# A change to a kernel

A Trainium2 kernel in raw Bass. Each change is traced through the code before it is run; then its result is given, and at the end why.

## The inputs

From the reference program:

~~~python
kernel_name = 'mk_seq_postln_d1_jaxref_r8_0b10b1'
~~~

The reference program's inputs, by name, type and shape:

~~~text
L0_attn_x: float32 [4, 1024, 128]
L0_attn_W_qkv: float32 [128, 3072]
L0_attn_W_f: float32 [64, 64]
L0_attn_b_f: float32 [64]
L0_attn_W_out: float32 [1024, 128]
L0_attn_b_out: float32 [128]
L0_ffn_W_exp: float32 [128, 512]
L0_ffn_b_exp: float32 [512]
L0_ffn_up_weights: float32 [9, 256, 2, 2]
L0_ffn_up_bias: float32 [512]
L0_ffn_down_weights: float32 [9, 256, 2, 2]
L0_ffn_W_con: float32 [512, 128]
L0_ffn_b_con: float32 [128]
L0_ffn_down_bias: float32 [128]
~~~

## The kernel

This version passes the check below. Parts that the changes do not touch are left out, as marked.

~~~python
import concourse.bass as bass
from concourse import mybir
from contextlib import ExitStack
def postln_linear_attention_butterfly_ffn_kernel(
    nc: bass.Bass,
    x: bass.AP,
    W_qkv: bass.AP,
    W_f: bass.AP,
    b_f: bass.AP,
    W_out: bass.AP,
    b_out: bass.AP,
    W_exp: bass.AP,
# ... lines 13 to 20 left out
):
# ... lines 22 to 25 left out
    BATCH, N, C = x.shape
    D = W_f.shape[0]
    HD = W_out.shape[0]
    HID = W_exp.shape[1]
    STAGES = up_weights.shape[0]
    PAIRS = HD // 128
    TILES = N // 128
    CH = 512
    CHUNKS = N // CH
    STEPS = CHUNKS * PAIRS
    QUADS = CH // 128
    QT = N // 4
    HT = HID // 128
    ALLCH = BATCH * CHUNKS
# ... lines 40 to 43 left out
    out_view = out.rearrange("b (h t p) c -> (b h) p t c", p=128, h=CHUNKS)
    ctx = ExitStack()
    with ctx:
# ... lines 47 to 59 left out
        wdn_h = sb("wdn_h", [128, HT, 128], fp32r)
        wdn_l = sb("wdn_l", [128, HT, 128], fp32r)
# ... lines 62 to 74 left out
        bcon_col = sb("bcon_col", [128, 1])
        bdn_raw = sb("bdn_raw", [128, 1])
        bdn_col = sb("bdn_col", [128, 1])
# ... lines 78 to 85 left out
        xT_h = sb("xT_h", [128, N], fp32r)
        xT_l = sb("xT_l", [128, N], fp32r)
        q = sb("q", [128, PAIRS, N])
# ... lines 89 to 93 left out
        ksum_cols = sb("ksum_cols", [128, PAIRS, 32])
        m_h = sb("m_h", [128, PAIRS, C], fp32r)
        m_l = sb("m_l", [128, PAIRS, C], fp32r)
# ... lines 97 to 103 left out
        x1 = sb("x1", [128, QUADS, C])
        x1T = sb("x1T", [128, BATCH * N])
        stats = sb("stats", [128, QUADS, 6])
        mean_var = sb("mean_var", [128, QUADS, 2])
        var_eps = sb("var_eps", [128, QUADS])
        rstd = sb("rstd", [128, QUADS])
        y_up = sb("y_up", [128, HID])
        y_bias = sb("y_bias", [1, HID])
        y_dn = sb("y_dn", [128, HID])
        coef_up = sb("coef_up", [128, 2 * HID])
        coef_dn = sb("coef_dn", [128, 2 * HID])
        term = sb("term", [128, 2, HID])
        bias_term = sb("bias_term", [1, 2, HID])
        coef_scratch = nc.dram_tensor("coef_scratch", [2, STAGES, 2 * HID], fp32, kind="Internal").ap()
        stats2 = sb("stats2", [128, QUADS, 6])
        mean_var2 = sb("mean_var2", [128, QUADS, 2])
        var_eps2 = sb("var_eps2", [128, QUADS])
        rstd2 = sb("rstd2", [128, QUADS])
        q_flat = q[:, :, :].rearrange("p a n -> p (a n)")
        wqkv_raw = q_flat[:, 0:3 * HD]
        wout_diag = q_flat[:, 3 * HD:5 * HD].rearrange("p (a h c) -> p a h c", a=PAIRS, h=2)
        wT = q_flat[:, 5 * HD:8 * HD]
        wcon_raw = attnT[:, :].rearrange("p (a c) -> p a c", a=HT)
        term_dve = [attnT[:, :], x1[:, :, :].rearrange("p t c -> p (t c)")]
        hid = [[k[:, 0, :], k[:, 1, :]], [kx[:, :], k_total[:, :]]]
        hid_h = [[k_h[:, 0, :], k_h[:, 1, :]],
                 [x_h[:, :, :].rearrange("p t c -> p (t c)"), x_l[:, :, :].rearrange("p t c -> p (t c)")]]
        hid_l = [[k_l[:, 0, :], k_l[:, 1, :]],
                 [wk_h[:, :], wk_l[:, :]]]
# ... lines 133 to 139 stand in the diff
        pc = pb("pc", [128, CH])
        pd = pb("pd", [128, CH])
        ring = [pz[:, 0:CH], pz[:, CH:2 * CH], pq[:, 0:CH], pq[:, CH:2 * CH]]
        early_ring = [pz[:, 0:CH], pz[:, CH:2 * CH], pa[:, CH:2 * CH]]
        xT_banks = [pz[:, 0:CH], pd[:, :]]
        s_wqkv = [sem(f"{n}_weights_loaded") for n in ("q", "k", "v")]
# ... lines 146 to 183 left out
        s_q = sem("q_relu")
# ... lines 185 to 209 left out
        s_x1c = sem("x1T_copied")
# ... lines 211 to 216 left out
        s_bc = sem("ffn_biases_done")
# ... lines 218 to 222 left out
        s_fxh = sem("ffn_x_hi")
        s_fxl = sem("ffn_x_lo")
        s_h = sem("hidden_projected")
        s_g = sem("hidden_gelu")
        s_gh = sem("hidden_hi")
        s_glp = sem("hidden_lo_pool")
        s_gld = sem("hidden_lo_dve")
        s_dp = sem("down_projected")
        s_y = sem("yT_done")
        s_yt = sem("y_transposed")
        s_st2 = sem("stats2_done")
# ... lines 234 to 237 left out
        s_out = sem("out_stored")
        HALF_STEPS = STEPS // 2
        HID_POOL = HT - 1
# ... lines 241 to 253 left out
        TURN_SLOT = TILES
        PART_SLOT = FIRST + 2
        PRE = 3
# ... lines 257 to 267 left out
        def _(sp):
            def column(dst, src):
                sp.dma_start(dst, src.rearrange("(p o) -> p o", o=1)).then_inc(s_bias, 16)
            def weights(part):
                cols = slice(part * HD, (part + 1) * HD)
                sp.dma_start(wqkv_raw[:, cols], W_qkv[:, cols]).then_inc(s_wqkv[part], 16)
            weights(1)
            sp.dma_start(xs[:, :, :], xs_view[0, :, :, :]).then_inc(s_xs, 16)
            sp.dma_start(bf_row[:, :], b_f.rearrange("(o n) -> o n", o=1).to_broadcast([128, D])).then_inc(s_bf, 16)
            weights(0)
            for h in range(2):
                sp.dma_start(bf_col[h * D:(h + 1) * D, :], b_f.rearrange("(p o) -> p o", o=1)).then_inc(s_bf, 16)
            weights(2)
            sp.wait_ge(s_zero, 1)
            wo = W_out.rearrange("(a h e) c -> h e a c", h=2, e=D)
            for h in range(2):
                sp.dma_start(wout_diag[h * D:(h + 1) * D, :, h, :], wo[h, :, :, :]).then_inc(s_wout, 16)
            sp.dma_start(y_up[:, :], W_exp).then_inc(s_wffn, 16)
            sp.dma_start(y_bias[:, :], b_exp.rearrange("(a n) -> a n", a=1)).then_inc(s_wffn, 16)
            sp.dma_start(wcon_raw, W_con.rearrange("(a p) c -> p a c", p=128)).then_inc(s_wffn, 16)
            def reorder(way, st):
                w = [up_weights, down_weights][way][st, :, :, :]
                src = w.rearrange("(hi lo) i j -> lo hi (i j)", lo=1 << st)
                dst = coef_scratch[way, st, :].rearrange("(lo hi f) -> lo hi f", lo=1 << st, f=4)
                sp.dma_start(dst, src).then_inc(s_order, 16)
            def load_up(n):
                if n:
                    sp.wait_ge(s_up, 3 * n)
                    sp.wait_ge(s_ub, 3 * n)
                row = coef_scratch[0, n, :].rearrange("(o n) -> o n", o=1)
                sp.dma_start(coef_up[:, :], row.to_broadcast([128, 2 * HID])).then_inc(s_cu, 16)
            def load_down(n):
                if n:
                    sp.wait_ge(s_dn, 3 * n)
                row = coef_scratch[1, STAGES - 1 - n, :].rearrange("(o n) -> o n", o=1)
                sp.dma_start(coef_dn[:, :], row.to_broadcast([128, 2 * HID])).then_inc(s_cd, 16)
            def reorder_steps(first, end):
# ... lines 305 to 307 left out
                sp.wait_ge(s_order, 32 * end)
# ... lines 309 to 315 left out
            column(bcon_col[:, :], b_con)
            column(bdn_raw[:, :], down_bias)
            for i in range(HT):
                column(bup_raw[:, i:i + 1], up_bias[i * 128:(i + 1) * 128])
            sp.dma_start(x_res[:, :, :], xs_view[0, :, :, :]).then_inc(s_xres, 16)
            def load_xs(b):
                sp.wait_ge(s_xTp, CHUNKS * b)
                sp.wait_ge(s_xh, b)
                sp.wait_ge(s_xl, b)
                sp.dma_start(xs[:, :, :], xs_view[b, :, :, :]).then_inc(s_xs, 16)
            load_xs(1)
            for n in range(2, PRE + 1):
                load_up(n)
                load_down(n)
            for b in range(BATCH - 1):
                if b + 2 < BATCH:
                    load_xs(b + 2)
                for n in range(PRE + PER_TURN * b + 1, PRE + PER_TURN * (b + 1) + 1):
                    if n < STAGES:
                        load_down(n)
                        load_up(n)
                    if n == PRE + PER_TURN * b + 1:
                        sp.wait_ge(s_x1p, CHUNKS * (b + 1))
# ... lines 339 to 345 stand in the diff
            g = nc.gpsimd
            g.memset(wf_diag[:, :], 0.0).then_inc(s_wfz, 1)
            g.memset(ident[:, :], 0.0).then_inc(s_const, 1)
            pool.wait_ge(s_const, 1)
            g.affine_select(out=ident[:, :], in_=ident[:, :], compare_op=ALU.not_equal, fill=1.0, base=0,
                            pattern=[[-1, 128]], channel_multiplier=1).then_inc(s_const, 1)
# ... lines 352 to 356 left out
            for part in range(2):
                for half in range(2):
                    rows = head_mask[half * D:(half + 1) * D, :, :]
                    g.affine_select(out=rows, in_=rows, compare_op=ALU.not_equal, fill=1.0,
                                    base=-half - 16 * part, pattern=[[-2, PAIRS], [1, 32]],
                                    channel_multiplier=0).then_inc(s_const, 1)
                    pool.wait_ge(s_const, 4 + 2 * part + half)
            def up_part(n, j):
                w = coef_up[:, :].rearrange("p (j i f) -> p i j f", i=2, f=2)
                y = y_up[:, :].rearrange("p (o j f) -> p o j f", o=1, f=2)
                if j < 2:
                    if j == 0:
                        pool.wait_ge(s_cu, 16 * (n + 1))
                    g.tensor_tensor(term[:, j, :].rearrange("p (i j) -> p i j", i=2), w[:, :, :, j],
                                    y[:, :, :, j].to_broadcast([128, 2, HID // 2]), ALU.mult).then_inc(s_up, 1)
                else:
                    pool.wait_ge(s_up, 3 * n + 2)
                    g.tensor_tensor(y_up[:, :], term[:, 0, :], term[:, 1, :], ALU.add).then_inc(s_up, 1)
# ... lines 375 to 378 left out
            def down_step(n):
                w = coef_dn[:, :].rearrange("p (j i f) -> p i j f", i=2, f=2)
                y = y_dn[:, :].rearrange("p (i j o) -> p i j o", i=2, o=1)
                pool.wait_ge(s_cd, 16 * (n + 1))
                pool.wait_ge(s_dn, 3 * n)
                for i in range(2):
                    g.tensor_tensor(term[:, i, :].rearrange("p (j f) -> p j f", f=2), w[:, i, :, :],
                                    y[:, i, :, :].to_broadcast([128, HID // 2, 2]), ALU.mult).then_inc(s_dn, 1)
                pool.wait_ge(s_dn, 3 * n + 2)
                g.tensor_tensor(y_dn[:, :], term[:, 0, :], term[:, 1, :], ALU.add).then_inc(s_dn, 1)
                pool.wait_ge(s_dn, 3 * n + 3)
# ... lines 390 to 392 left out
            def k_sum(b, s):
# ... lines 394 to 396 left out
                if s == 1:
                    if not isinstance(b, int):
                        pool.wait_ge(s_kcol, b)
                    g.tensor_tensor(k_total[:, :], k[:, 0, :], k[:, 1, :], ALU.add).then_inc(s_ks, 1)
                else:
                    pool.wait_ge(s_ks, b * SUMS + s - 1)
                    g.tensor_tensor(k_total[:, :], k_total[:, :], k[:, s % 2, :], ALU.add).then_inc(s_ks, 1)
            def qn_lo(b, a):
                if a % 2:
                    return
                pool.wait_ge(s_qnh, b * STEPS + a + 1)
                g.tensor_tensor(qn_l[:, a % 4, :], qn[:, a % 2, :], qn_h[:, a % 4, :].bitcast(fp32),
                                ALU.subtract).then_inc(s_qnlp, 1)
            def ln_rstd(c, ve, rs, mv, s_in, s_mid, s_done):
                pool.wait_ge(s_in, QUADS * (c + 1))
                g.tensor_tensor(ve, mv, ln_eps[:, :].to_broadcast([128, QUADS]), ALU.add).then_inc(s_mid, 1)
                pool.wait_ge(s_mid, c + 1)
                g.tensor_tensor(rs, ve, minus_half[:, :].to_broadcast([128, QUADS]), ALU.pow).then_inc(s_done, 1)
            def rstd_1(c):
                ln_rstd(c, var_eps[:, :], rstd[:, :], mean_var[:, :, 1], s_mv, s_ve, s_rs)
            def rstd_2(c):
                ln_rstd(c, var_eps2[:, :], rstd2[:, :], mean_var2[:, :, 1], s_mv2, s_ve2, s_rs2)
            def hidden_lo(c, r, tiles):
                for i in tiles:
                    pool.wait_ge(s_gh, 2 * c + i // 2 + 1)
                    g.tensor_tensor(tile_of(hid_l[r], i), tile_of(hid[r], i), tile_of(hid_h[r], i).bitcast(fp32),
                                    ALU.subtract).then_inc(s_glp, 1)
# ... lines 424 to 426 left out
            parts = [(n, j) for n in range(1, PRE) for j in range(3)]
# ... lines 428 to 431 left out
            with pool.Fori(0, BATCH - 1) as b:
                x_lo(b + 1)
                n = PRE + PER_TURN * b
                for s in range(SLOTS):
# ... lines 436 to 441 left out
                    if s == TURN_SLOT:
                        down_step(n)
                rstd_1(CHUNKS * b)
                up_step(n)
                rstd_1(CHUNKS * b + 1)
                for m in range(1, PER_TURN):
# ... lines 448 to 453 stand in the diff
                    hidden_lo(0, 0, [0, 1])
                if s == 3:
                    hidden_lo(0, 0, [2])
                if s == 4:
                    hidden_lo(1, 1, [0])
                if s == 5:
# ... lines 460 to 467 stand in the diff
            rstd_2(0)
            hidden_lo(2, 0, [2])
            def turn(c, r):
                hidden_lo(c + 1, 1 - r, [0])
                rstd_2(c - 1)
                hidden_lo(c + 1, 1 - r, range(1, HID_POOL))
# ... lines 474 to 480 stand in the diff
        def _(pe):
            t = nc.tensor
            def product(dst, pairs, start, stop):
                for n, (lhsT, rhs) in enumerate(pairs):
                    last = t.matmul(dst, lhsT, rhs, start=start and n == 0, stop=stop and n == len(pairs) - 1)
                return last
            def split(dst, lhs, rhs, start=True, stop=True):
                (lh, ll), (rh, rl) = lhs, rhs
                return product(dst, [(lh, rh), (lh, rl), (ll, rh)], start, stop)
            def transpose_tiles(dst, src):
                for i in range(QUADS):
                    last = t.transpose(dst[:, i * 128:(i + 1) * 128], src(i), ident[:, :])
                return last
# ... lines 494 to 497 left out
            def fold_wf(grp, dst):
                for i in range(4):
                    col = (grp * 4 + i) * 128
                    last = t.matmul(dst[:, i * 128:(i + 1) * 128], wT[:, col:col + 128], wf_diag[:, :],
                                    start=True, stop=True)
                last.then_inc(s_fold, 1)
# ... lines 504 to 507 left out
            def project_k(b, s):
                if s % QUADS == 0:
                    pe.wait_ge(s_xTh, CHUNKS * b + s // QUADS + 1)
                    pe.wait_ge(s_xTl, CHUNKS * b + s // QUADS + 1)
                tok = slice(s * 128, (s + 1) * 128)
                for half in range(2):
                    if s:
                        pe.wait_ge(s_kb, b * 2 * TILES + 2 * (s - 1) + half + 1)
                    cols = slice(half * CH, (half + 1) * CH)
                    split(pz[:, cols], (xT_h[:, tok], xT_l[:, tok]), (wk_h[:, cols], wk_l[:, cols])).then_inc(s_kp, 1)
            def add_kx(b, s):
                pe.wait_ge(s_kh, b * TILES + s + 1)
                pe.wait_ge(s_kl, b * TILES + s + 1)
                if s == 0:
                    pe.wait_ge(s_xh, b + 1)
                    pe.wait_ge(s_xl, b + 1)
                    if not isinstance(b, int):
                        pe.wait_ge(s_ml, b)
                for half in range(2):
                    cols = slice(half * CH, (half + 1) * CH)
                    last = split(pa[:, cols], (x_h[:, s, :], x_l[:, s, :]),
                                 (k_h[:, s % 2, cols], k_l[:, s % 2, cols]), s == 0, s == TILES - 1)
                last.then_inc(s_kxt, 1)
            def project_q(b, i):
                p, c = i // CHUNKS, i % CHUNKS
                if isinstance(b, int):
# ... lines 534 to 536 left out
                    elif i >= 2:
                        pe.wait_ge(s_q, i - 1)
                elif i == 0:
                    pe.wait_ge(s_kb, (b + 1) * 2 * TILES)
                elif i == EARLY_Q:
                    pe.wait_ge(s_qn, b * STEPS)
                elif 2 <= i < EARLY_Q:
                    pe.wait_ge(s_q, b * STEPS + i - 1)
                elif i >= EARLY_Q + 2:
                    pe.wait_ge(s_q, b * STEPS + i - 3)
                cols = slice(c * CH, (c + 1) * CH)
                split(q_bank(b, i), (wq_h[:, p, :], wq_l[:, p, :]), (xT_h[:, cols], xT_l[:, cols])).then_inc(s_qp, 1)
            def ksum(b):
                pe.wait_ge(s_kx, b + 1)
                pe.wait_ge(s_ks, SUMS * (b + 1))
                for p in range(PAIRS):
                    last = t.matmul(pa[:, p:p + 1], k_total[:, p * 128:(p + 1) * 128], ones[:, :],
                                    start=True, stop=True)
                last.then_inc(s_kcol, 1)
            def add_norm(b, p):
                if p == 0:
                    pe.wait_ge(s_kcm, b + 1)
                    if not isinstance(b, int):
                        pe.wait_ge(s_atc, CHUNKS * b)
                pe.wait_ge(s_q, b * STEPS + CHUNKS * (p + 1))
                for j in range(4):
                    last = t.matmul(pc[32 * j:32 * j + 32, 0:QT], ksum_cols[:, p, :],
                                    q[:, p, j * QT:(j + 1) * QT], start=p == 0, stop=p == PAIRS - 1)
                if p == PAIRS - 1:
                    last.then_inc(s_np, 1)
            def head_maps(b):
                pe.wait_ge(s_kx, b + 1)
                for p in range(PAIRS):
                    for h in range(2):
                        last = t.matmul(pa[h * D:(h + 1) * D, p * 128:(p + 1) * 128],
                                        kx[:, (2 * p + h) * D:(2 * p + h + 1) * D], vo[:, 2 * p + h, :],
                                        start=True, stop=True)
                last.then_inc(s_m, 1)
            def spread(b, a):
# ... lines 576 to 578 left out
                if a >= 2:
                    pe.wait_ge(s_qn, b * STEPS + a - 1)
# ... lines 581 to 583 left out
            def add_attn(b, a):
# ... lines 585 to 589 left out
                pe.wait_ge(s_qnh, b * STEPS + a + 1)
                wait_qn_lo(pe, b, a)
                split(pc[:, :], (m_h[:, p, :], m_l[:, p, :]), (qn_h[:, a % 4, :], qn_l[:, a % 4, :]),
                      p == 0, p == PAIRS - 1).then_inc(s_at, 1)
# ... lines 594 to 596 left out
            def transpose_x1(c, dst):
                pe.wait_ge(s_x1, c + 1)
                transpose_tiles(dst, lambda i: x1[:, i, :]).then_inc(s_x1t, 1)
# ... lines 600 to 625 left out
            for n, dst in enumerate([pq[:, 0:CH], pq[:, CH:], pc[:, :], pd[:, :]]):
                for i in range(2):
                    pair = 2 * n + i
                    col = 2 * HD + pair * 128
                    last = t.matmul(dst[:, i * 256:(i + 1) * 256], wT[:, col:col + 128],
                                    wout_diag[:, pair, :, :].rearrange("p h c -> p (h c)"), start=True, stop=True)
                last.then_inc(s_fold, 1)
            for s in range(2, TILES + 2):
# ... lines 634 to 637 left out
                if s == 2:
                    pe.wait_ge(s_wffn, 48)
                    transpose_tiles(pd, lambda i: wcon_raw[:, i, :]).then_inc(s_wct, 1)
                for i in first_q(s)[1:]:
                    project_q(0, i)
            project_q(0, STEPS - 2)
            ksum(0)
            project_q(0, STEPS - 1)
            for p in range(PAIRS - 1):
                add_norm(0, p)
            pe.wait_ge(s_wcc, 1)
            with t.Fori(0, BATCH - 1) as b:
                pe.wait_ge(s_q, b * STEPS + STEPS - 2)
                transpose_x(b + 1, xT_banks)
                add_norm(b, PAIRS - 1)
                head_maps(b)
                for s in range(SLOTS):
                    if s < TILES:
                        project_k(b + 1, s)
                    if s == TURN_SLOT:
                        transpose_attn(CHUNKS * b, pd)
# ... lines 659 to 679 left out
                for i in range(EARLY_Q, STEPS):
                    project_q(b + 1, i)
                    n = i - EARLY_Q
                    if n == 0:
                        transpose_x1(CHUNKS * b, pd)
                    if n == 1:
                        ksum(b + 1)
                    if n == 2:
                        pe.wait_ge(s_x1c, CHUNKS * b + 1)
                        transpose_attn(CHUNKS * b + 1, pd)
                    if n >= 3:
                        add_norm(b + 1, n - 3)
                    if i == STEPS - 2:
# ... lines 693 to 706 stand in the diff
                if i == 0:
                    pe.wait_ge(s_fxh, c + 1)
                    pe.wait_ge(s_fxl, c + 1)
                cols = slice(i * 128, (i + 1) * 128)
                tok = slice(r * CH, (r + 1) * CH)
                split(bank, (wup_h[:, cols], wup_l[:, cols]), (xT_h[:, tok], xT_l[:, tok])).then_inc(s_h, 1)
            def up(c, r):
                for i in range(HT):
                    pe.wait_ge(s_g, HT * (c - 1) + i + 1)
                    up_tile(c, r, i, ring[i])
            def early_up(u):
                n = len(early_ring)
                if u == 0:
                    pe.wait_ge(s_bc, 2)
# ... lines 721 to 723 left out
                    pe.wait_ge(s_wdh, 1)
                    pe.wait_ge(s_wdl, 1)
                if u == 2:
                    pe.wait_ge(s_mh, BATCH)
                    pe.wait_ge(s_ml, BATCH)
                if u >= n:
# ... lines 730 to 753 stand in the diff
                    spread(last_b, a)
                if s == COPY_SLOT:
                    transpose_attn(ALLCH - 2, pd)
                for u in ups[:1]:
                    early_up(u)
                for a in adds(s)[:1]:
                    add_attn(last_b, a)
# ... lines 761 to 764 left out
                for a in adds(s)[1:]:
                    add_attn(last_b, a)
            early_up(10)
            pe.wait_ge(s_qn, BATCH * STEPS)
            transpose_attn(ALLCH - 1, pq[:, 0:CH])
            transpose_x1(ALLCH - 2, pc)
            early_up(11)
            down_tile(1, 1, 0)
            down_tile(1, 1, 1)
# ... lines 774 to 781 stand in the diff
                    c = 2 * i + r
                    up(c + 1, 1 - r)
                    transpose_y(c - 1)
                    down(c, r)
# ... lines 786 to 794 stand in the diff
            act.wait_ge(s_wfz, 1)
            for h in range(2):
                act.dma_start(wf_diag[h * D:(h + 1) * D, h * D:(h + 1) * D], W_f).then_inc(s_wf, 16)
            a_.activation(warm[0:D, :], wf_diag[0:D, D:D + 1], ACT.Copy)
            def hi(dst, src, done):
                a_.activation(dst, src, ACT.Copy).then_inc(done, 1)
            def wT_copy(n, grp, bank):
                act.wait_ge(s_wT, n)
                a_.activation(wT[:, grp * CH:(grp + 1) * CH], bank, ACT.Copy).then_inc(s_wTa, 1)
            def xT_hi(b, c, bank):
                act.wait_ge(s_xTp, CHUNKS * b + c + 1)
                hi(xT_h[:, c * CH:(c + 1) * CH], bank, s_xTh)
            def x_hi(b):
                hi(x_h[:, :, :], xs[:, :, :], s_xh)
# ... lines 809 to 812 left out
            def k_hi(b, s):
# ... lines 814 to 816 left out
                hi(k_h[:, s % 2, :], k[:, s % 2, :], s_kh)
            def kx_copy(b):
                act.wait_ge(s_kxt, TILES * (b + 1))
                a_.activation(kx[:, :], pa[:, :], ACT.Copy).then_inc(s_kx, 1)
            def q_relu(b, i):
                p, c = i // CHUNKS, i % CHUNKS
                act.wait_ge(s_qp, b * STEPS + i + 1)
                if not isinstance(b, int):
                    act.wait_ge(s_qn, (b - 1) * STEPS + c * PAIRS + p + 1)
                a_.activation(q[:, p, c * CH:(c + 1) * CH], q_bank(b, i), ACT.Relu, bias=bf_col[:, :])\
                    .then_inc(s_q, 1)
            def qn_hi(b, a):
                act.wait_ge(s_qn, b * STEPS + a + 1)
                if a >= 4:
                    act.wait_ge(s_at, b * STEPS + a - 3)
                hi(qn_h[:, a % 4, :], qn[:, a % 2, :], s_qnh)
            def attn_copy(c):
                act.wait_ge(s_at, PAIRS * (c + 1))
                a_.activation(attnT[:, :], pc[:, :], ACT.Identity, bias=bout_col[:, :]).then_inc(s_atc, 1)
            def tokens(c):
                return x1T[:, c * CH:(c + 1) * CH] if isinstance(c, int) else x1T[:, bass.ds(c * CH, CH)]
            def x1T_copy(c, bank):
                act.wait_ge(s_x1t, c + 1)
                a_.activation(tokens(c), bank, ACT.Copy).then_inc(s_x1c, 1)
            def m_hi(b):
                act.wait_ge(s_m, b + 1)
                hi(m_h[:, :, :].rearrange("p a c -> p (a c)"), pa[:, :], s_mh)
            def norm_eps(b):
                act.wait_ge(s_np, b + 1)
                a_.activation(recip[:, :], pc[:, 0:QT], ACT.Copy, bias=NORM_EPS).then_inc(s_ne, 1)
            def recip_hi(b):
                act.wait_ge(s_r, b + 1)
                hi(recip_h[:, :], recip[:, :], s_rh)
            wT_copy(1, 2, pz[:, 0:CH])
            xT_hi(0, 0, pa[:, 0:CH])
# ... lines 852 to 867 left out
            for n, bank in [(0, pq[:, 0:CH]), (2, pc[:, :])]:
                act.wait_ge(s_fold, 5 + n)
                a_.activation(vo_flat[:, n * CH:(n + 1) * CH], bank, ACT.Copy).then_inc(s_voa, 1)
            k_hi(0, 1)
            act.wait_ge(s_fold, 8)
            for s in range(2, TILES + 2):
# ... lines 874 to 878 left out
                if s == 2:
                    act.wait_ge(s_wct, 1)
                    a_.activation(y_dn[:, :], pd[:, :], ACT.Copy).then_inc(s_wcc, 1)
                for i in first_q(s)[1:]:
                    q_relu(0, i)
                if s == 4:
                    act.wait_ge(s_row, 2)
                    hi(select[:, :, :], row_head[:, :].rearrange("p (h o) -> p h o", o=1)
# ... lines 887 to 892 left out
            q_relu(0, STEPS - 2)
            q_relu(0, STEPS - 1)
            act.wait_ge(s_bias, 16 * (3 + HT))
            with a_.Fori(0, BATCH - 1) as b:
# ... lines 897 to 917 left out
                kx_copy(b + 1)
                attn_copy(CHUNKS * b + 1)
                for i in range(EARLY_Q, STEPS):
                    q_relu(b + 1, i)
                    if i == EARLY_Q:
                        x1T_copy(CHUNKS * b, pd[:, :])
# ... lines 924 to 933 stand in the diff
                    act.wait_ge(s_glp, HID_POOL * (c - 1))
                    act.wait_ge(s_gld, c - 1)
                a_.activation(tile_of(hid[r], i), bank, ACT.Gelu, bias=bup_col[:, i:i + 1]).then_inc(s_g, 1)
                if i % 2:
                    act.wait_ge(s_g, HT * c + i + 1)
                    if i == 1 and (not isinstance(c, int) or c >= 2):
                        act.wait_ge(s_dp, c - 1)
                    hi(hid_h[r][i // 2], hid[r][i // 2], s_gh)
            def gelu(c, r):
                for i in range(HT):
                    gelu_tile(c, r, i, ring[i])
            def early_gelu(u):
                gelu_tile(u // HT, u // HT % 2, u % HT, early_ring[u % len(early_ring)])
            norm_eps(last_b)
# ... lines 948 to 958 stand in the diff
                for a in spreads(s):
                    qn_hi(last_b, a)
                if s == COPY_SLOT - 1:
# ... lines 962 to 979 stand in the diff
        def _(dve):
            v = nc.vector
            def lo(dst, src, high, done):
                v.tensor_tensor(dst, src, high.bitcast(fp32), ALU.subtract).then_inc(done, 1)
            def wT_copy(n, grp, bank):
                dve.wait_ge(s_wT, n)
                v.tensor_copy(wT[:, grp * CH:(grp + 1) * CH], bank).then_inc(s_wTd, 1)
            def xT_lo(b, c, bank):
                dve.wait_ge(s_xTh, CHUNKS * b + c + 1)
                cols = slice(c * CH, (c + 1) * CH)
                lo(xT_l[:, cols], bank, xT_h[:, cols], s_xTl)
            def k_bias(b, s):
                for half in range(2):
# ... lines 993 to 996 left out
                    if half == 0 and s < 2 and not isinstance(b, int):
                        dve.wait_ge(s_ks, b * SUMS)
                        dve.wait_ge(s_kl, b * TILES)
                    cols = slice(half * CH, (half + 1) * CH)
                    v.tensor_tensor(k[:, s % 2, cols].rearrange("p (h d) -> p h d", d=D),
                                    pz[:, cols].rearrange("p (h d) -> p h d", d=D),
                                    bf_row[:, :].rearrange("p (o d) -> p o d", o=1).to_broadcast([128, CH // D, D]),
                                    ALU.add).then_inc(s_kb, 1)
            def k_lo(b, s):
                dve.wait_ge(s_kh, b * TILES + s + 1)
                lo(k_l[:, s % 2, :], k[:, s % 2, :], k_h[:, s % 2, :], s_kl)
            def normalise_q(b, a):
                c, p = a // PAIRS, a % PAIRS
                dve.wait_ge(s_rb, b * STEPS + a + 1)
                if a >= 2:
                    wait_qn_lo(dve, b, a - 2)
                v.tensor_tensor(qn[:, a % 2, :], q[:, p, c * CH:(c + 1) * CH], pq[:, (a % 2) * CH:(a % 2 + 1) * CH],
                                ALU.mult).then_inc(s_qn, 1)
            def qn_lo(b, a):
                dve.wait_ge(s_qnh, b * STEPS + a + 1)
                lo(qn_l[:, a % 4, :], qn[:, a % 2, :], qn_h[:, a % 4, :], s_qnld)
            def add_x(b, c, bank):
# ... lines 1019 to 1023 left out
                v.tensor_tensor(x1[:, :, :], bank.rearrange("p (t c) -> p t c", t=QUADS),
                                x_res[:, c * QUADS:(c + 1) * QUADS, :], ALU.add).then_inc(s_x1p, 1)
            def norm_stats_1(b, c):
                n = CHUNKS * b + c
                dve.wait_ge(s_x1p, n + 1)
                for i in range(QUADS):
                    v.bn_stats(stats[:, i, :], x1[:, i, :]).then_inc(s_st, 1)
                dve.wait_ge(s_st, QUADS * (n + 1))
                v.memset(scratch[:, :], 0.0)
                for i in range(QUADS):
                    v.bn_aggr(mean_var[:, i, :], stats[:, i, :]).then_inc(s_mv, 1)
            def layer_norm_1(b, c, bank):
                add_x(b, c, bank)
                norm_stats_1(b, c)
            def layer_norm_1_end(b, c):
                dve.wait_ge(s_rs, CHUNKS * b + c + 1)
                for i in range(QUADS):
                    ins = v.tensor_scalar(x1[:, i, :], x1[:, i, :], mean_var[:, i, 0:1], rstd[:, i:i + 1],
                                          ALU.subtract, ALU.mult)
                ins.then_inc(s_x1, 1)
            def bias_step(n):
                w = coef_up[0:1, :].rearrange("p (j i f) -> p i j f", i=2, f=2)
                y = y_bias[:, :].rearrange("p (o j f) -> p o j f", o=1, f=2)
                dve.wait_ge(s_cu, 16 * (n + 1))
                for f in range(2):
                    v.tensor_tensor(bias_term[:, f, :].rearrange("p (i j) -> p i j", i=2), w[:, :, :, f],
                                    y[:, :, :, f].to_broadcast([1, 2, HID // 2]), ALU.mult).then_inc(s_ub, 1)
                dve.wait_ge(s_ub, 3 * n + 2)
                v.tensor_tensor(y_bias[:, :], bias_term[:, 0, :], bias_term[:, 1, :], ALU.add).then_inc(s_ub, 1)
                dve.wait_ge(s_ub, 3 * n + 3)
            def down_step(n):
                w = coef_dn[:, :].rearrange("p (j i f) -> p i j f", i=2, f=2)
                y = y_dn[:, :].rearrange("p (i j o) -> p i j o", i=2, o=1)
                dve.wait_ge(s_wcc, 1)
                dve.wait_ge(s_cd, 16 * (n + 1))
                for i in range(2):
                    v.tensor_tensor(term_dve[i].rearrange("p (j f) -> p j f", f=2), w[:, i, :, :],
                                    y[:, i, :, :].to_broadcast([128, HID // 2, 2]), ALU.mult).then_inc(s_dn, 1)
                dve.wait_ge(s_dn, 3 * n + 2)
                v.tensor_tensor(y_dn[:, :], term_dve[0], term_dve[1], ALU.add).then_inc(s_dn, 1)
                dve.wait_ge(s_dn, 3 * n + 3)
            def m_lo(b):
                dve.wait_ge(s_mh, b + 1)
                lo(m_l[:, :, :].rearrange("p a c -> p (a c)"), pa[:, :],
                   m_h[:, :, :].rearrange("p a c -> p (a c)"), s_ml)
            def ksum_mask(b):
                dve.wait_ge(s_kcol, b + 1)
                v.tensor_tensor(ksum_cols[:, :, :], head_mask[:, :, :],
                                pa[:, 0:PAIRS].rearrange("p (a o) -> p a o", o=1).to_broadcast([128, PAIRS, 32]),
                                ALU.mult).then_inc(s_kcm, 1)
            def reciprocal(b):
                dve.wait_ge(s_ne, b + 1)
                v.reciprocal(recip[:, :], recip[:, :]).then_inc(s_r, 1)
            def recip_split(b, c):
                dve.wait_ge(s_rh, b + 1)
                for j in range(2 * c, 2 * c + 2):
                    rows = slice(32 * j, 32 * j + 32)
                    v.scalar_tensor_tensor(recip_parts[rows, j * QT:(j + 1) * QT], recip_h[rows, :].bitcast(fp32),
                                           part_b[rows, :], recip[rows, :], ALU.mult, ALU.add).then_inc(s_rp, 1)
            v.memset(wout_diag, 0.0).then_inc(s_zero, 1)
            wT_copy(2, 3, pz[:, CH:])
            xT_lo(0, 0, pa[:, 0:CH])
            for half, bank in enumerate([pc, pd]):
                cols = slice(half * CH, (half + 1) * CH)
                dve.wait_ge(s_wh, half + 1)
                lo(wk_l[:, cols], bank[:, :], wk_h[:, cols], s_wl)
            wT_copy(4, 1, pq[:, CH:])
            dve.wait_ge(s_bf, 48)
            k_bias(0, 0)
            xT_lo(0, 1, pa[:, CH:])
            wq_lf = wq_l[:, :, :].rearrange("p a m -> p (a m)")
            wq_hf = wq_h[:, :, :].rearrange("p a m -> p (a m)")
            for half, bank in enumerate([pc, pd]):
                cols = slice(half * CH, (half + 1) * CH)
                dve.wait_ge(s_wh, 3 + half)
                lo(wq_lf[:, cols], bank[:, :], wq_hf[:, cols], s_wl)
            wT_copy(6, 5, pq[:, CH:])
            k_bias(0, 1)
            vo_flat = vo[:, :, :].rearrange("p a m -> p (a m)")
            for n, bank in [(1, pq[:, CH:]), (3, pd[:, :])]:
                dve.wait_ge(s_fold, 5 + n)
                v.tensor_copy(vo_flat[:, n * CH:(n + 1) * CH], bank).then_inc(s_vod, 1)
            k_lo(0, 0)
            dve.wait_ge(s_const, 2)
            v.reduce_sum(row_head[:, :], ident[:, :].rearrange("p (k i) -> p i k", i=16),
                         axis=mybir.AxisListType.X).then_inc(s_row, 1)
            part_cols = ident[:, :].rearrange("p (k b i) -> p b k i", b=2, i=16)[:, 1, :, :]
            v.reduce_sum(row_part[:, :], part_cols, axis=mybir.AxisListType.XY).then_inc(s_row, 1)
            dve.wait_ge(s_wffn, 48)
            for s in range(2, TILES + 1):
# ... lines 1114 to 1123 stand in the diff
            with v.Fori(0, BATCH - 1) as b:
                xT_lo(b + 1, 0, xT_banks[0])
                reciprocal(b)
                for s in range(SLOTS):
                    if s < TILES:
                        k_bias(b + 1, s)
                    for a in spreads(s - 1)[1:]:
# ... lines 1131 to 1145 left out
                    if s == TURN_SLOT:
                        layer_norm_1(b, 0, pd[:, :])
                layer_norm_1_end(b, 0)
                ksum_mask(b + 1)
                layer_norm_1(b, 1, pd[:, :])
                bias_step(PRE + PER_TURN * b)
                layer_norm_1_end(b, 1)
                for n in range(1, PER_TURN):
                    bias_step(PRE + PER_TURN * b + n)
# ... lines 1155 to 1199 stand in the diff
                for a in spreads(s):
                    normalise_q(last_b, a)
                if s == PART_SLOT:
# ... lines 1203 to 1241 stand in the diff
def kernel(**inputs):
    import numpy as _np
    import concourse.bacc as _bacc
    from concourse import mybir as _mybir
    from concourse.bass_utils import run_bass_kernel_spmd as _run
    nc = _bacc.Bacc("TRN2", target_bir_lowering=False, num_devices=1)
    arrays, args = {}, []
# ... lines 1249 to 1257 left out
~~~

## The check

Each version is built for the chip and then run in the instruction-level simulator with its race detector on. The run must end, and the outputs must be finite and agree with the reference within bounds. A version can fail by a data race, a semaphore race, a deadlock, NaN or inf, wrong values, a read of memory that it has not written, or a refusal by the build. The simulator fills memory that was never written with NaN and refuses most reads of bytes that still belong to an earlier tile. The race detector takes semaphore waits and drains, with what follows from them, as order. Queue order serves between TensorE's matmuls and transposes, except in the row-tile case below; on another engine it does not order a compute instruction's write after an earlier compute instruction's read, whatever the distance. It also counts as data races, when nothing orders them, two engines on one PSUM bank and 32-partition quadrant, reads included; two matmuls from different row tiles of one tiling mode into one bank and quadrant; and two Pool instructions in which different Q7 cores both read or both write the same 16 partitions, the cores being counted from each operand's start partition. A wait on an engine's compute instruction covers its earlier compute instructions. Most reads of SBUF or PSUM bytes last written under another tensor's name are refused, padding included.

## Change 1, to the kernel above

~~~diff
--- before.py
+++ after.py
@@ -133,7 +133,7 @@
         def tile_of(pairs, i):
             return pairs[i // 2][:, (i % 2) * CH:(i % 2 + 1) * CH]
         yT = y_up[:, :]
-        y_out = y_dn[:, :].rearrange("p (t c) -> p t c", t=QUADS)
+        y_out = [term[:, r, :].rearrange("p (t c) -> p t c", t=QUADS) for r in range(2)]
         pz = pb("pz", [128, 2 * CH])
         pa = pb("pa", [128, 2 * CH])
         pq = pb("pq", [128, 2 * CH])
@@ -339,7 +339,7 @@
                         sp.dma_start(x_res[:, :, :], xs_view[b + 1, :, :, :]).then_inc(s_xres, 16)
             for c in range(ALLCH):
                 sp.wait_ge(s_yo, c + 1)
-                sp.dma_start(out_view[c, :, :, :], y_out).then_inc(s_out, 16)
+                sp.dma_start(out_view[c, :, :, :], y_out[c % 2]).then_inc(s_out, 16)
             sp.wait_ge(s_out, 16 * ALLCH)
         @block.gpsimd
         def _(pool):
@@ -448,6 +448,8 @@
                     down_step(n + m)
                     up_step(n + m)
             for s in range(FIRST, SLOTS):
+                if s == TURN_SLOT:
+                    rstd_1(ALLCH - 2)
                 for a in spreads(s):
                     qn_lo(BATCH - 1, a)
                 if s == 2:
@@ -460,8 +462,6 @@
                     hidden_lo(1, 1, [1])
                 if s == 6:
                     hidden_lo(1, 1, [2])
-                if s == TURN_SLOT:
-                    rstd_1(ALLCH - 2)
             hidden_lo(2, 0, [0])
             rstd_1(ALLCH - 1)
             hidden_lo(2, 0, [1])
@@ -474,7 +474,9 @@
             with pool.Fori(1, ALLCH // 2 - 1) as i:
                 for r in range(2):
                     turn(2 * i + r, r)
-            turn(ALLCH - 2, 0)
+            hidden_lo(ALLCH - 1, 1, [0])
+            rstd_2(ALLCH - 3)
+            hidden_lo(ALLCH - 1, 1, [2])
             rstd_2(ALLCH - 2)
             rstd_2(ALLCH - 1)
         @block.tensor
@@ -693,14 +695,13 @@
                         transpose_x1(CHUNKS * b + 1, pd)
                 pe.wait_ge(s_x1c, CHUNKS * (b + 1))
             last_b = BATCH - 1
-            pe.wait_ge(s_q, last_b * STEPS + STEPS - 2)
+            add_norm(last_b, PAIRS - 1)
+            head_maps(last_b)
             pe.wait_ge(s_ub, 3 * STAGES)
             for i in range(HT):
                 last = t.matmul(pz[:, i:i + 1], y_bias[:, i * 128:(i + 1) * 128], ones[0:1, :],
                                 start=True, stop=True)
             last.then_inc(s_bT, 1)
-            add_norm(last_b, PAIRS - 1)
-            head_maps(last_b)
             pe.wait_ge(s_dn, 3 * STAGES)
             transpose_tiles(pz[:, CH:], lambda i: y_dn[:, i * 128:(i + 1) * 128]).then_inc(s_wdt, 1)
             def up_tile(c, r, i, bank):
@@ -730,24 +731,30 @@
                     pe.wait_ge(s_g, u - n + 1)
                 up_tile(u // HT, u // HT % 2, u % HT, early_ring[u % n])
             def down_tile(c, r, i):
-                if i == 0 and (not isinstance(c, int) or c):
+                last_one = isinstance(c, int) and c == ALLCH - 1
+                bank = pa[:, CH:] if last_one else pa[:, 0:CH]
+                if i == 0 and (not isinstance(c, int) or c) and not last_one:
                     pe.wait_ge(s_y, c)
-                if i < HID_POOL:
+                if last_one and i % 2:
+                    pe.wait_ge(s_gld, c + i // 2 + 1)
+                elif last_one:
+                    pe.wait_ge(s_glp, HID_POOL * c + i // 2 + 1)
+                elif i < HID_POOL:
                     pe.wait_ge(s_glp, HID_POOL * c + i + 1)
                 else:
                     pe.wait_ge(s_gld, c + 1)
-                last = split(pa[:, 0:CH], (wdn_h[:, i, :], wdn_l[:, i, :]),
+                last = split(bank, (wdn_h[:, i, :], wdn_l[:, i, :]),
                              (tile_of(hid_h[r], i), tile_of(hid_l[r], i)), i == 0, i == HT - 1)
                 if i == HT - 1:
                     last.then_inc(s_dp, 1)
             def down(c, r):
                 for i in range(HT):
                     down_tile(c, r, i)
-            def transpose_y(c):
+            def transpose_y(c, bank=pd):
                 pe.wait_ge(s_y, c + 1)
-                if not isinstance(c, int) or c:
+                if bank is pd and (not isinstance(c, int) or c):
                     pe.wait_ge(s_yo, c)
-                transpose_tiles(pd, lambda i: yT[:, i * 128:(i + 1) * 128]).then_inc(s_yt, 1)
+                transpose_tiles(bank, lambda i: yT[:, i * 128:(i + 1) * 128]).then_inc(s_yt, 1)
             for s in range(FIRST, SLOTS):
                 ups = LAST_UP.get(s, [])
                 for a in spreads(s):
@@ -774,8 +781,8 @@
             transpose_y(0)
             down_tile(1, 1, 2)
             down_tile(1, 1, 3)
-            transpose_x1(ALLCH - 1, pq[:, CH:])
-            pe.wait_ge(s_x1c, ALLCH)
+            pe.wait_ge(s_x1c, ALLCH - 1)
+            transpose_x1(ALLCH - 1, pc)
             pe.wait_ge(s_g, HT * 3 - 2)
             with t.Fori(1, ALLCH // 2 - 1) as i:
                 for r in range(2):
@@ -786,9 +793,10 @@
             up(ALLCH - 1, 1)
             transpose_y(ALLCH - 3)
             down(ALLCH - 2, 0)
-            transpose_y(ALLCH - 2)
             down(ALLCH - 1, 1)
-            transpose_y(ALLCH - 1)
+            transpose_y(ALLCH - 2, pc)
+            pe.wait_ge(s_g, HT * ALLCH)
+            transpose_y(ALLCH - 1, pz)
         @block.scalar
         def _(act):
             a_ = nc.scalar
@@ -924,10 +932,6 @@
                     if i == STEPS - 2:
                         x1T_copy(CHUNKS * b + 1, pd[:, :])
             last_b = BATCH - 1
-            def ffn_x_hi(c, r):
-                if not isinstance(c, int) or c >= 2:
-                    act.wait_ge(s_h, HT * (c - 1))
-                hi(xT_h[:, r * CH:(r + 1) * CH], tokens(c), s_fxh)
             def gelu_tile(c, r, i, bank):
                 act.wait_ge(s_h, HT * c + i + 1)
                 if i == 0 and (not isinstance(c, int) or c >= 2):
@@ -948,11 +952,9 @@
             act.wait_ge(s_up, 3 * STAGES)
             hi(wup_h[:, :], y_up[:, :], s_wuh)
             recip_hi(last_b)
-            ffn_x_hi(0, 0)
             m_hi(last_b)
             act.wait_ge(s_wdt, 1)
             hi(wdn_h[:, :, :].rearrange("p a c -> p (a c)"), pz[:, CH:], s_wdh)
-            ffn_x_hi(1, 1)
             a_.activation(warm[0:D, :], wf_diag[0:D, D:D + 1], ACT.Gelu)
             act.wait_ge(s_bc, 2)
             for s in range(FIRST, SLOTS):
@@ -962,18 +964,13 @@
                     attn_copy(ALLCH - 2)
                 for u in LAST_UP.get(s, []):
                     early_gelu(u)
-                if s == 3:
-                    ffn_x_hi(2, 0)
-                if s == 6:
-                    ffn_x_hi(3, 1)
             attn_copy(ALLCH - 1)
             early_gelu(10)
             x1T_copy(ALLCH - 2, pc[:, :])
             early_gelu(11)
-            x1T_copy(ALLCH - 1, pq[:, CH:])
+            x1T_copy(ALLCH - 1, pc[:, :])
             with a_.Fori(1, ALLCH // 2 - 1) as i:
                 for r in range(2):
-                    ffn_x_hi(2 * i + r + 2, r)
                     gelu(2 * i + r + 1, 1 - r)
             gelu(ALLCH - 1, 1)
         @block.vector
@@ -1114,10 +1111,12 @@
                 if s < TILES:
                     k_bias(0, s)
                 k_lo(0, s - 1)
-                if s % 2 == 0 and s // 2 <= PRE:
+                if s % 2 == 0 and s // 2 < PRE:
                     bias_step(s // 2 - 1)
-                if s % 2 and s // 2 <= PRE:
+                if s % 2 and s // 2 < PRE:
                     down_step(s // 2 - 1)
+            bias_step(PRE - 1)
+            down_step(PRE - 1)
             dve.wait_ge(s_const, 7)
             ksum_mask(0)
             dve.wait_ge(s_part, 2)
@@ -1155,45 +1154,51 @@
             last_b = BATCH - 1
             def tokens(c):
                 return x1T[:, c * CH:(c + 1) * CH] if isinstance(c, int) else x1T[:, bass.ds(c * CH, CH)]
-            def ffn_x_lo(c, r):
+            def split_x1(c, r):
+                cols = slice(r * CH, (r + 1) * CH)
+                dve.wait_ge(s_x1c, c + 1)
+                if not isinstance(c, int) or c >= 2:
+                    dve.wait_ge(s_h, HT * (c - 1))
+                v.tensor_copy(xT_h[:, cols], tokens(c)).then_inc(s_fxh, 1)
                 dve.wait_ge(s_fxh, c + 1)
-                lo(xT_l[:, r * CH:(r + 1) * CH], tokens(c), xT_h[:, r * CH:(r + 1) * CH], s_fxl)
+                lo(xT_l[:, cols], tokens(c), xT_h[:, cols], s_fxl)
+            def hidden_lo_tile(c, r, i):
+                dve.wait_ge(s_gh, 2 * c + i // 2 + 1)
+                lo(tile_of(hid_l[r], i), tile_of(hid[r], i), tile_of(hid_h[r], i), s_gld)
             def hidden_lo(c, r):
-                for i in range(HID_POOL, HT):
-                    dve.wait_ge(s_gh, 2 * (c + 1))
-                    lo(tile_of(hid_l[r], i), tile_of(hid[r], i), tile_of(hid_h[r], i), s_gld)
-            def residual(c):
+                hidden_lo_tile(c, r, HT - 1)
+            def residual(c, bank=pa[:, 0:CH]):
                 dve.wait_ge(s_dp, c + 1)
-                v.scalar_tensor_tensor(yT, pa[:, 0:CH], bdn_col[:, :], tokens(c), ALU.add, ALU.add).then_inc(s_y, 1)
-            def layer_norm_2(c):
+                v.scalar_tensor_tensor(yT, bank, bdn_col[:, :], tokens(c), ALU.add, ALU.add).then_inc(s_y, 1)
+            def layer_norm_2(c, bank=pd):
                 dve.wait_ge(s_yt, c + 1)
                 for i in range(QUADS):
-                    v.bn_stats(stats2[:, i, :], pd[:, i * 128:(i + 1) * 128]).then_inc(s_st2, 1)
+                    v.bn_stats(stats2[:, i, :], bank[:, i * 128:(i + 1) * 128]).then_inc(s_st2, 1)
                 dve.wait_ge(s_st2, QUADS * (c + 1))
                 v.memset(scratch[:, :], 0.0)
                 for i in range(QUADS):
                     v.bn_aggr(mean_var2[:, i, :], stats2[:, i, :]).then_inc(s_mv2, 1)
-            def layer_norm_2_end(c):
+            def layer_norm_2_end(c, r, bank=pd):
                 dve.wait_ge(s_rs2, c + 1)
-                if not isinstance(c, int) or c:
-                    dve.wait_ge(s_out, 16 * c)
+                if not isinstance(c, int) or c >= 2:
+                    dve.wait_ge(s_out, 16 * (c - 1))
                 for i in range(QUADS):
-                    ins = v.tensor_scalar(y_out[:, i, :], pd[:, i * 128:(i + 1) * 128],
+                    ins = v.tensor_scalar(y_out[r][:, i, :], bank[:, i * 128:(i + 1) * 128],
                                           mean_var2[:, i, 0:1], rstd2[:, i:i + 1], ALU.subtract, ALU.mult)
                 ins.then_inc(s_yo, 1)
+            reciprocal(last_b)
+            v.tensor_tensor(bdn_col[:, :], bcon_col[:, :], bdn_raw[:, :], ALU.add).then_inc(s_bc, 1)
             dve.wait_ge(s_bT, 1)
             v.tensor_tensor(bup_col[:, :], bup_raw[:, :], pz[:, 0:HT], ALU.add).then_inc(s_bc, 1)
-            v.tensor_tensor(bdn_col[:, :], bcon_col[:, :], bdn_raw[:, :], ALU.add).then_inc(s_bc, 1)
-            reciprocal(last_b)
             dve.wait_ge(s_wuh, 1)
             lo(wup_l[:, :], y_up[:, :], wup_h[:, :], s_wul)
             recip_split(last_b, 0)
-            ffn_x_lo(0, 0)
+            split_x1(0, 0)
             m_lo(last_b)
             dve.wait_ge(s_wdh, 1)
             lo(wdn_l[:, :, :].rearrange("p a c -> p (a c)"), pz[:, CH:],
                wdn_h[:, :, :].rearrange("p a c -> p (a c)"), s_wdl)
-            ffn_x_lo(1, 1)
+            split_x1(1, 1)
             for s in range(FIRST, SLOTS):
                 for a in spreads(s - 1)[1:]:
                     qn_lo(last_b, a)
@@ -1203,39 +1208,40 @@
                     recip_split(last_b, 1)
                     hidden_lo(0, 0)
                 if s == 4:
-                    ffn_x_lo(2, 0)
+                    split_x1(2, 0)
                 if s == 6:
                     hidden_lo(1, 1)
                 if s == 7:
-                    ffn_x_lo(3, 1)
+                    split_x1(3, 1)
                     add_x(last_b, 0, pd[:, :])
                     norm_stats_1(last_b, 0)
                 if s == 8:
                     residual(0)
-                    layer_norm_1_end(last_b, 0)
+            layer_norm_1_end(last_b, 0)
             layer_norm_1(last_b, 1, pq[:, 0:CH])
             layer_norm_2(0)
             layer_norm_1_end(last_b, 1)
             hidden_lo(2, 0)
             residual(1)
-            layer_norm_2_end(0)
+            layer_norm_2_end(0, 0)
             with v.Fori(1, ALLCH // 2 - 1) as i:
                 for r in range(2):
                     c = 2 * i + r
-                    ffn_x_lo(c + 2, r)
+                    split_x1(c + 2, r)
                     layer_norm_2(c - 1)
                     hidden_lo(c + 1, 1 - r)
                     residual(c)
-                    layer_norm_2_end(c - 1)
+                    layer_norm_2_end(c - 1, 1 - r)
             layer_norm_2(ALLCH - 3)
-            hidden_lo(ALLCH - 1, 1)
+            hidden_lo_tile(ALLCH - 1, 1, 1)
+            layer_norm_2_end(ALLCH - 3, 1)
+            hidden_lo_tile(ALLCH - 1, 1, 3)
             residual(ALLCH - 2)
-            layer_norm_2_end(ALLCH - 3)
-            layer_norm_2(ALLCH - 2)
-            residual(ALLCH - 1)
-            layer_norm_2_end(ALLCH - 2)
-            layer_norm_2(ALLCH - 1)
-            layer_norm_2_end(ALLCH - 1)
+            layer_norm_2(ALLCH - 2, pc)
+            residual(ALLCH - 1, pa[:, CH:])
+            layer_norm_2_end(ALLCH - 2, 0, pc)
+            layer_norm_2(ALLCH - 1, pz)
+            layer_norm_2_end(ALLCH - 1, 1, pz)
 _INS = ['L0_attn_x', 'L0_attn_W_qkv', 'L0_attn_W_f', 'L0_attn_b_f', 'L0_attn_W_out', 'L0_attn_b_out',
         'L0_ffn_W_exp', 'L0_ffn_b_exp', 'L0_ffn_up_weights', 'L0_ffn_up_bias', 'L0_ffn_down_weights',
         'L0_ffn_W_con', 'L0_ffn_b_con', 'L0_ffn_down_bias']
~~~

### Trace

1. The diff in order.
- `y_out` moves from `y_dn` to the two halves of `term`, and the SP store picks `y_out[c % 2]`.
- Pool: `rstd_1(ALLCH - 2)` goes to the head of slot TURN_SLOT. The last `turn` is unrolled, with Pool doing hidden tiles 0 and 2 only (`s_glp`).
- PE: the wait on `s_q` before the bias matmuls is removed; `add_norm` (pc) and `head_maps` (pa) now precede the `s_bT` matmuls (pz).
- PE: the last `down` goes to `pa[:, CH:]` with new counts on `s_glp` and `s_gld`. `transpose_y` may target pc and pz. `transpose_x1(ALLCH - 1)` goes to pc, and the wait on `s_x1c` drops to ALLCH-1.
- ACT: `ffn_x_hi` is removed; the last `x1T_copy` reads pc.
- DVE: `bias_step(2)` and `down_step(2)` leave the slot loop. `split_x1` replaces the hi/lo pair (`s_fxh`, `s_fxl`, xT_h, xT_l). `bdn_col` and `reciprocal` move up. `layer_norm_2_end` changes its wait on `s_out`. `layer_norm_1_end(last_b, 0)` follows the slots. The ending is reordered.

2. Sizes. `wT` ends at 8*HD inside PAIRS*N. The k halves give HD=1024, PAIRS=8, N=1024, CHUNKS=2, STEPS=16, TILES=8, HT=4 and QUADS=4. Each `term` half holds 512 elements, so `(t c)` with t=4 gives [128,4,128], the old shape.

3. Is `term` free when DVE writes it? Pool's up steps are covered by ACT's `act.wait_ge(s_up, 3 * STAGES)` and then `s_wuh`. Its down steps are covered by PE's `s_dn` wait, then `s_wdt` and `s_wdh`. DVE waits `s_wuh` and `s_wdh` before the tail, so the region is free.

4. Stores. SP runs `sp.wait_ge(s_yo, c + 1)` and then a DMA with `.then_inc(s_out, 16)`. It does not wait on `s_out` between stores. The DVE wait was `s_out >= 16*c` and is now, for c >= 2, `dve.wait_ge(s_out, 16 * (c - 1))`.
- c=0 and c=1: no wait. They write term halves 0 and 1; stores 0 and 1 are issued after `s_yo` 1 and 2.
- c=2: wait `s_out >= 16`, then write half 0, which store 0 reads.
- Can store 1 already be in flight? Its trigger is `s_yo` = 2, from `layer_norm_2_end(1)`, which precedes c=2 in DVE order. It can be.
- Is store 1 issued only after store 0 has landed? Neither SP nor `layer_norm_2_end(1)` waits on `s_out`, so it is not.

5. What does 16 prove at c=2? Two stores, each adding 16, may be outstanding on one semaphore. The Trainium skill's DMA page says completion is not FIFO per issuing engine. It also says that with two in-flight DMAs on one semaphore, a wait can pass on the later one's engine completions before the earlier has landed. Store 1's increments can therefore meet the wait meant for store 0. The old wait asked for 16*c with exactly c stores issued, so all had to land.

6. Does another path order store 0 before the wait? `s_yo`, `s_yt`, `s_y` and `s_rs2` come from engines that never wait on `s_out`. At a middle trip c=4 the wait is 48, with stores 0 to 3 issued. The wait at c=3 (32) was ambiguous in the same way. At c=ALLCH-1 the wait is 16*(ALLCH-2), with ALLCH-1 stores possibly issued. The ambiguity recurs at every c >= 2.

7. Do the printed lines elsewhere wait for part of what is in flight? `s_wqkv` has one semaphore per part. `s_bf` is awaited at its full 48, and `s_wffn` at 48 for three loads. `load_up`, `load_down` and `load_xs` wait for consumption before reloading. The `s_out` wait is thus a new pattern.

8. Pool's `rstd_1` first in slot 8: could it starve `qn_lo`? It waits on `s_mv` from DVE slot 7, whose `add_x` needs attention steps 0 to 7 of the chunk. DVE itself must normalise these in slots up to 7, before `add_x`. Their Pool `qn_lo` calls share those slots, so no cycle follows. The body of `spreads` is left out.

9. PE reorder. `add_norm(last_b, 7)` waits `s_q >= last_b*16 + 16`, stronger than the removed 14. That frees pz for the bias matmuls. pa is free through `s_kx` and the earlier `s_kcm`.

10. `bdn_col` now precedes the `s_bT` wait. Its inputs come by DMA. ACT waits `s_bias` in full before its loop, and DVE's `reciprocal` waits `s_ne` from a later ACT instruction, which closes it.

11. `split_x1`. At c=0, `reciprocal` has waited on ACT work that follows every `q_relu`, hence every projection reading xT_h. For c >= 2 the wait `s_h >= 4*(c-1)` covers the chunk using that half. `s_fxh` is awaited before `lo` reads the copy. A DVE copy into fp32r is new; DVE already writes fp32r in `lo`, but the Trainium skill does not say how it rounds. That stays a small risk.

12. Removed wait `s_x1c >= ALLCH` on PE. Which gelus did it cover? ring[1] was last read by `early_gelu(10)`, which needs `s_g` 11, while `up(3)` tile 1 waits only for 10. The new wait `s_x1c >= ALLCH - 1` follows `early_gelu(10)` on ACT, so it still covers the bank. ring[3] is no longer the transpose target, and `s_qn` covers its older readers.

13. Last chunk, c=ALLCH-1. Pool gives `s_glp` 3c+1 and 3c+2 for tiles 0 and 2. DVE gives `s_gld` c+1 and c+2 for tiles 1 and 3. The formula with `i // 2 + 1` matches all four. `pa[:, CH:]` was last read by gelu 11, long passed. pz is guarded by `s_g >= HT * ALLCH`. yT is rewritten only after `layer_norm_2(ALLCH-2, pc)` has waited `s_yt`. rstd2 is rewritten only after the `bn_aggr` instructions that follow its readers.

14. Moved `bias_step(2)` and `down_step(2)`. SP issues `load_up(2)` and `load_down(2)` before `load_up(3)` waits for `s_ub` 9, so both inputs arrive. Pool's `down_step(3)` waits `s_dn` 9, so the handover holds.

15. Weighing. Bank moves, counts and relocated steps close. The one fault is double buffering the output while keeping a single `s_out`. From c=2 the wait for 16 can be met by store 0 or store 1, with nothing ordering the two. The same gap would let DVE overwrite a half still being stored, but the ambiguous wait is met first. The forecast is a semaphore race on `s_out`, with a data race on `term` as its consequence.

Verdict before the run: it fails with a semaphore race (chance of passing: 10 in 100).

### Result

The version failed with a semaphore race.

~~~text
SemaphoreRace: DVE (I-3237) waits for semaphore $195 out_stored >= 16, which can be met by SP (I-154) (incremented it to 16) and also by SP (I-156) (incremented it to 32): on hardware the wait may pass after either.
~~~

## Trying a fix

Steps 4 to 6 found it: DVE's wait `out_stored >= 16` at c=2 is met by store 0 (I-154, to 16) or store 1 (I-156, to 32). Each `term` half needs its own semaphore, so that only the earlier stores of that half count.

~~~diff
--- before.py
+++ after.py
@@ -236,5 +236,5 @@
         s_rs2 = sem("rstd2_done")
         s_yo = sem("y_normalised")
-        s_out = sem("out_stored")
+        s_out = [sem(f"out_stored_{r}") for r in range(2)]
         HALF_STEPS = STEPS // 2
         HID_POOL = HT - 1
@@ -340,6 +340,7 @@
             for c in range(ALLCH):
                 sp.wait_ge(s_yo, c + 1)
-                sp.dma_start(out_view[c, :, :, :], y_out[c % 2]).then_inc(s_out, 16)
-            sp.wait_ge(s_out, 16 * ALLCH)
+                sp.dma_start(out_view[c, :, :, :], y_out[c % 2]).then_inc(s_out[c % 2], 16)
+            for r in range(2):
+                sp.wait_ge(s_out[r], 16 * (ALLCH // 2))
         @block.gpsimd
         def _(pool):
@@ -1182,5 +1183,5 @@
                 dve.wait_ge(s_rs2, c + 1)
                 if not isinstance(c, int) or c >= 2:
-                    dve.wait_ge(s_out, 16 * (c - 1))
+                    dve.wait_ge(s_out[r], 8 * (c - r))
                 for i in range(QUADS):
                     ins = v.tensor_scalar(y_out[r][:, i, :], bank[:, i * 128:(i + 1) * 128],
~~~

Before chunk c, half r has had (c - r) / 2 stores, so `8 * (c - r)` asks for all of them: 16 at c=2 and c=3, 32 at c=4. The next store of that half needs the `s_yo` that follows the wait. The loop's first trip waits for 0, as before. The final waits add up to ALLCH stores. The risks are one more semaphore, a left-out use of `s_out`, and a fault in the reordered ending that this one hid; all look small. Chance of passing: 87 in 100.

The patched version passed the check.

The run confirms that one semaphore per half ends the race, and that neither the left-out lines nor the semaphore count stood in the way; the patched version was not run on a chip. The patch cures the fault: `8 * (c - r)` counts every earlier store of the half about to be rewritten. In the loop's first trip only the call for c=1 waits for 0; the call for c=2 waits for 16. It keeps the double buffering and the overlap of two stores, and gives up nothing but one more semaphore. No other printed place needs the same mend.

## Why change 1 failed

The deciding rule is that of the Trainium skill's DMA page: a full increment proves that a transfer is done only if no later DMA in flight can fill the count, which calls for one semaphore per buffer in flight. Before the change the wait for `16 * c` was sound, because exactly c stores were issued by then.

A chip could be harmed: early engine completions of store 1 can fill the count while store 0 still reads half 0, which DVE then overwrites.

The trace in hindsight. Steps 4 and 5 decided it, and they hold where it matters: two stores are outstanding on `s_out` at the wait of c=2.

Two details are false. Step 4 says "c=0 and c=1: no wait", but c=1 runs inside `v.Fori` at i=1, r=0, where `not isinstance(c, int)` holds, so a wait for 16*0 = 0 is emitted. For the same reason its later sentence that `layer_norm_2_end(1)` does not wait on `s_out` is inexact. The wait is met at once, so the argument stands. Step 6 says that `s_yo`, `s_yt`, `s_y` and `s_rs2` come from engines that never wait on `s_out`, but `s_yo` and `s_y` come from DVE, which waits on it in `layer_norm_2_end`. Before the wait at c=2 its only such wait is the one for 0, so no other path orders the stores and the conclusion of the step stands.

Step 8 rested on the left-out body of `spreads`. Step 11 left the rounding of the fp32r copy open. The patched version keeps the changes of both steps, so the check accepts them.

To carry over. When an output buffer is doubled and its reuse wait is relaxed to leave one DMA outstanding, check whether a later DMA on the same semaphore can be issued before the awaited one lands. If it can, a partial count does not say which one finished; give each buffer its own semaphore and count only the DMAs of that buffer.
